# A change to a kernel

A Trainium2 kernel in raw Bass. Each change is traced through the code before it is run; then its result is given, and at the end why.

## The inputs

From the reference program:

~~~python
kernel_name = 'mk_seq_preln_d1_jaxref_r4_9b5737'
~~~

The reference program's inputs, by name, type and shape:

~~~text
L0_attn_x: float32 [8, 1024, 256]
L0_attn_mem: float32 [64, 256]
L0_attn_wq: float32 [256, 256]
L0_attn_wk: float32 [256, 256]
L0_attn_wv: float32 [256, 256]
L0_attn_wo: float32 [256, 256]
L0_attn_w1: float32 [1024, 256]
L0_attn_b1: float32 [1024]
L0_attn_w2: float32 [256, 1024]
L0_attn_b2: float32 [256]
L0_attn_lin1: float32 [256, 256]
L0_attn_lin2: float32 [256, 256]
L0_attn_alpha: float32 []
L0_attn_theta: float32 []
L0_ffn_gate_w: float32 [8, 256]
L0_ffn_gate_b: float32 [8]
L0_ffn_W1: float32 [8, 256, 1024]
L0_ffn_b1: float32 [8, 1024]
L0_ffn_W2: float32 [8, 1024, 256]
L0_ffn_b2: float32 [8, 256]
~~~

## The kernel

This version passes the check below. Parts that the changes do not touch are left out, as marked.

~~~python
import numpy as np
import concourse.bass as bass
from concourse import mybir
from concourse.alu_op_type import AluOpType as ALU
from contextlib import ExitStack
F32 = mybir.dt.float32
F32R = mybir.dt.float32r
BF16 = mybir.dt.bfloat16
I32 = mybir.dt.int32
U16 = mybir.dt.uint16
ACTF = mybir.ActivationFunctionType
AX = mybir.AxisListType
P = 128
B, S, D = 8, 1024, 256
HID = 1024
HEADS, DH = 4, 64
NMEM = 64
NT = B * S
NBLK = NT // P
GRP = 4
NGRP = NBLK // GRP
NPAIR = NBLK // 2
KC = D // P
HC = HID // P
E, TOPK = 8, 2
# ... lines 26 to 32 left out
NPR = 3
T = GRP * P
SIZES = [GRP] * (NBLK // GRP)
NCH = len(SIZES)
NZ = 3
# ... lines 38 to 59 left out
    def at(self, *key):
        n = self.count.get(key if len(key) > 1 else key[0], 0)
        return self.sem, self.base + n * self.step if n else 0
# ... lines 63 to 68 left out
        self.engine, self.seen = engine, {}
    def wait_ge(self, sem, value):
        if value > self.seen.get(sem.num, 0):
            self.engine.wait_ge(sem, value)
            self.seen[sem.num] = value
# ... lines 74 to 85 left out
        self.keys = [sb(f"keys_{k}", [P, KC * 9 * P], F32R) for k in ("h", "l")]
# ... lines 87 to 154 left out
def attention_phase(nc, io, sems, shared, next_xT, next_b1, oT_out):
    with ExitStack() as ctx:
        made = []
        def sb(name, shape, dt=F32):
            return ctx.enter_context(nc.sbuf_tensor(name, shape, dt))
        def ps(name, shape, dt=F32):
            return ctx.enter_context(nc.psum_tensor(name, shape, dt))
        def signal(name, events, step=1):
            made.append(Signal(sems, name, events, step))
            return made[-1]
        pr = [sb(f"prob{i}", [P, HEADS, 2 * P]) for i in range(NPR)]
# ... lines 166 to 169 left out
        neg_half = sb("neg_half", [P, GRP])
# ... lines 171 to 175 left out
        w1h, w1l = shared.w1
# ... lines 177 to 200 left out
        use = bank_order()
        turn = {u: n for n, u in enumerate(use)}
        kinds = {k: [u[1:] for u in use if u[0] == k] for k in ("x", "qk", "v", "o")}
# ... lines 204 to 225 left out
        exp_made, pt_high, av_full = (signal(n, turns) for n in ("exp_made", "pt_high", "av_full"))
        out_full, w1_high, w2T_high = signal("out_full", kinds["o"]), signal("w1_high", range(4)), signal("w2T_high", range(2))
        half_set, rstd_made = signal("half_set", [0]), signal("rstd_made", groups)
        xT_low, prob_made = signal("xT_low", kinds["x"]), signal("prob_made", turns)
# ... lines 230 to 246 left out
        def bank(*u):
            return ps_p[turn[u] % 3]
        def freed(*u):
            n = turn[u] - 3
            if n < 0:
                return half_set.sem, 0
            kind, *key = use[n]
            return {"x": xT_high, "qk": qk_low, "v": v_low, "o": out_full}[kind].at(*key)
# ... lines 255 to 349 left out
        def scalar(e):
# ... lines 351 to 387 left out
            def soft(g):
                p, sm = pr[g % NPR], small[g % NPR]
# ... lines 390 to 436 left out
        def vector(e):
# ... lines 438 to 491 left out
            def maxima(g):
                p, sm, mask = pr[g % NPR], small[g % NPR], place(g)[2]
# ... lines 494 to 504 left out
            def invert(g):
                sm = small[g % NPR]
# ... lines 507 to 551 left out
        def gpsimd(e):
# ... lines 553 to 564 left out
            def normalise(g):
                p, sm = pr[g % NPR], small[g % NPR]
# ... lines 567 to 698 left out
def gradient_banks():
    z = [("z", g, i) for g in range(TILES) for i in range(2)]
    out = [("hT", g, i) for g in range(2) for i in range(2)] + [("pred", 0), ("dT", 0)]
    for p in range(1, PAIRS):
# ... lines 703 to 710 left out
        g1 = [("g1", p - 1, t) for t in range(4)]
# ... lines 712 to 723 left out
def final_part(C):
    return C, len(parts_of(C)) - 1
# ... lines 726 to 731 left out
def gradient_phase(nc, io, sems, shared, halves, g1, g2, b1n, b2n, first_xT, b1_in, oT_out, chunk_in):
    with ExitStack() as ctx:
        made = []
        def sb(name, shape, dt=F32):
            return ctx.enter_context(nc.sbuf_tensor(name, shape, dt))
        def ps(name, shape, dt=F32):
            return ctx.enter_context(nc.psum_tensor(name, shape, dt))
        def signal(name, events, step=1):
            made.append(Signal(sems, name, events, step))
            return made[-1]
# ... lines 742 to 744 left out
        w1h, w1l = shared.w1
        w2Th, w2Tl = shared.w2T()
        w2h, w2l = sb("w2_h", [P, KC, HID], F32R), sb("w2_l", [P, KC, HID], F32R)
# ... lines 748 to 774 left out
        kinds = {k: [u[1:] if len(u) > 2 else u[1] for u in z_use + other_use if u[0] == k]
                 for k in ("z", "hT", "pred", "dT", "dh", "g2", "g1")}
        tiles, pairs = range(TILES), range(PAIRS)
        cols = [slice(0, 512), slice(512, 1024)]
# ... lines 779 to 786 left out
        z_done, hT_done, pred_done, dT_done, dh_done, g2_done, g1_done = (
# ... lines 788 to 801 left out
        xT_low, xn_low = signal("g_xT_low", pairs), signal("g_xn_low", pairs)
        w2_low = signal("w2_low", range(2))
# ... lines 804 to 811 left out
        w2_high = signal("w2_high", range(2))
# ... lines 813 to 817 left out
        def bank(*u):
            return banks[turn[u] % ZBANKS if u[0] == "z" else ZBANKS + turn[u] % (8 - ZBANKS)]
        def freed(*u):
            if u[0] == "z":
                n = turn[u] - ZBANKS
                return rest_made.at(*z_use[n][1:]) if n >= 0 else bits_set.at(turn[u])
            n = turn[u] - (8 - ZBANKS)
            if n < 0:
                return zeroed.sem, 0
            kind, *key = other_use[n]
            return {"hT": hT_low, "pred": dp_made, "dT": dp_low, "dh": dz_half,
                    "g2": g2_added, "g1": g1_added}[kind].at(*key)
# ... lines 830 to 838 left out
        def tensor(e):
# ... lines 840 to 847 left out
            def transpose_h(p, b):
                g = 2 * p + b
                for half in range(2):
                    acc = bank("hT", g, half)
# ... lines 852 to 857 left out
            def predict(p):
                N, acc = blocks_of(p) * P, bank("pred", p)
# ... lines 860 to 870 left out
            def transpose_d(p):
                acc = bank("dT", p)
# ... lines 873 to 886 left out
            def accumulate_w2(p, t):
                n, acc = blocks_of(p), bank("g2", p, t)
# ... lines 889 to 953 left out
        def scalar(e):
            act = Engine(e)
            def round_xT(p):
                N = blocks_of(p) * P
# ... lines 958 to 965 left out
            def seed(n):
                if n < len(z_use):
                    _, g, i = z_use[n]
# ... lines 969 to 1010 left out
            def round_dT(p):
                N = blocks_of(p) * P
# ... lines 1013 to 1103 left out
        def vector(e):
            dve = Engine(e)
            def rest_xT(p):
                N = blocks_of(p) * P
# ... lines 1108 to 1139 left out
            def residual(p):
                s, N, acc = p % 2, blocks_of(p) * P, bank("pred", p)
                dve.wait_ge(*pred_done.at(p))
                dve.wait_ge(*b2_in.at(0))
                dve.wait_ge(*oT_in[s].at(p))
                dve.wait_ge(*dT_done.at(p - 1))
                dve.wait_ge(*dT_low.at(p - 1))
                for m in range(KC):
                    i = e.scalar_tensor_tensor(
                        dpf[:, m, 0:N], acc[:, m * 2 * P:m * 2 * P + N], b2c[:, m:m + 1], oT_f[s][:, m, 0:N],
                        ALU.add, ALU.subtract, accum_out=db2[:, m, p:p + 1])
                i.then_inc(*dp_made(p))
                if p == NPAIR:
                    dve.wait_ge(*dp_made.at(p))
                    dve.wait_ge(*scale_in.at(0))
                    for m in range(KC):
                        i = e.tensor_tensor(dpf[:, m, 0:N], dpf[:, m, 0:N], row_scale[:], ALU.mult)
                    i.then_inc(*mem_scaled(0))
                    dve.wait_ge(*mem_scaled.at(0))
                    for m in range(KC):
                        i = e.tensor_reduce(db2[:, m, p:p + 1], dpf[:, m, 0:N], AX.X, ALU.add)
                    i.then_inc(*mem_scaled(1))
            def rest_dT(p):
                N = blocks_of(p) * P
# ... lines 1164 to 1182 left out
                e.tensor_tensor(dst, bank("g2", p, t)[:], dst, ALU.add).then_inc(*g2_added(p, t))
# ... lines 1184 to 1188 left out
                e.tensor_tensor(dst, bank("g1", p, t)[:], dst, ALU.add).then_inc(*g1_added(p, t))
# ... lines 1190 to 1199 left out
                e.scalar_tensor_tensor(dst, bank("g2", NPAIR, t)[:], rates[:, 3:4], dst, ALU.mult, ALU.add).then_inc(*g2_added(NPAIR, t))
# ... lines 1201 to 1204 left out
                e.scalar_tensor_tensor(dst, bank("g1", NPAIR, t)[:], rates[:, 3:4], dst, ALU.mult, ALU.add).then_inc(*g1_added(NPAIR, t))
# ... lines 1206 to 1427 left out
    for C in range(NCH):
# ... lines 1429 to 1431 left out
def merge_phase(nc, io, sems, shared, routed, halves, g1, g2, b1n, b2n, chunk_in, first_w1, first_w2):
    with ExitStack() as ctx:
        made = []
        def sb(name, shape, dt=F32):
            return ctx.enter_context(nc.sbuf_tensor(name, shape, dt))
        def ps(name, shape, dt=F32):
            return ctx.enter_context(nc.psum_tensor(name, shape, dt))
        def signal(name, events, step=1, new=False):
            made.append(Signal(sems, name, events, step, new))
            return made[-1]
        w1h, w1l = shared.w1
        w2h, w2l = routed.w2
# ... lines 1444 to 1447 left out
        earlier, ones = sb("m_before", [P, P], BF16), sb("m_ones", [P, P], BF16)
        experts = sb("expert_ids", [P, E])
        neg_half = sb("m_neg_half", [P, GRP])
# ... lines 1451 to 1458 left out
        hh, hl = sb("m_hh", [P, HC, T], F32R), sb("m_hl", [P, HC, T], F32R)
        om = sb("memT", [P, KC, T])
        omh, oml = (t[:, 2 * KC * D:2 * KC * D + KC * T].rearrange("p (k t) -> p k t", k=KC) for t in shared.keys)
        ga, gb = sb("gate1", [P, KC, T]), sb("gate2", [P, KC, T])
        x1 = [sb("x1_0", [P, GRP, D]), shared.oT[:].rearrange("p (j d) -> p j d", j=GRP)]
# ... lines 1464 to 1472 stand in the diff
        pos_e, pos = sb("router_pos_e", [P, TOPK, GRP, E]), sb("router_pos", [P, TOPK, GRP])
        keep = sb("router_keep", [P, TOPK, GRP])
        slots, slots2 = sb("router_slot", [P, TOPK, GRP]), sb("router_slot2", [P, TOPK, GRP])
        sidx = routed.slot
        tokens = sb("token_numbers", [P, NBLK])
        ps_z = [ps(f"m_ps_z{i}", [P, T]) for i in range(NZ)]
# ... lines 1479 to 1481 left out
        ps_l, ps_c = ps_s[:, 0:GRP * E], ps_s[:, GRP * E:]
        x_v = io["x"].rearrange("(b p) d -> p b d", p=P)
        x1_v = io["out"].rearrange("(b p) d -> p b d", p=P)
        use = merge_banks()
        turn = {u: n for n, u in enumerate(use)}
        kinds = {k: [u[1:] for u in use if u[0] == k] for k in ("gate1", "gate2", "om")}
        chunks = range(NCH)
# ... lines 1489 to 1497 left out
        z_done = signal("m_z_done", hidden_of)
        gate1_done, gate2_done, om_done = (signal(f"m_{k}_done", kinds[k]) for k in ("gate1", "gate2", "om"))
        merged_T, x2T_done, logits_done = (signal(n, tails) for n in ("merged_T", "x2T_done", "logits_done"))
        counts_done = signal("counts_done", chunks)
        h_made, h_low_last = signal("m_h_made", hidden_of), signal("m_h_low_last", chunks)
        xT_low, oT_low = signal("m_xT_low", chunks[1:]), signal("m_oT_low", chunks)
        lin_low, w2_low = signal("lin_low", range(2)), signal("m_w2_low", range(2))
        om_low = signal("m_om_low", kinds["om"])
        term1 = signal("m_term1", chunks)
# ... lines 1507 to 1514 stand in the diff
        xT_high, oT_high = signal("m_xT_high", chunks[1:]), signal("m_oT_high", chunks)
# ... lines 1516 to 1522 stand in the diff
        rstd_made = signal("m_rstd_made", tails)
        def bank(*u):
            return ps_o[turn[u] % 2]
        def freed(*u):
            n = turn[u] - 2
            if n < 0:
# ... lines 1529 to 1534 stand in the diff
        def low_made(C, t):
            return h_low_last.at(C) if t == HC - 1 else h_low.at(C, t)
        def tensor(e):
            pe = Engine(e)
            def hidden(C, t):
                mc, N = slice(t * P, (t + 1) * P), SIZES[C] * P
                pe.wait_ge(*xT_low.at(C))
                pe.wait_ge(*h_made.at(*earlier_hidden(C, t, NZ)))
                matmul_split(e, ps_z[(HC * C + t) % NZ][:, 0:N], [(w1h[:, k, mc], w1l[:, k, mc]) for k in range(KC)],
                             [(xTh[:, k, 0:N], xTl[:, k, 0:N]) for k in range(KC)]).then_inc(*z_done(C, t))
            def gate1(C):
                (wh, wl), N = lin[0], SIZES[C] * P
                for m in range(KC):
# ... lines 1548 to 1551 left out
                    matmul_split(e, bank("gate1", C, m)[:, 0:N], [(wh[:, k, mc], wl[:, k, mc]) for k in range(KC)],
                                 [(oTh[:, k, 0:N], oTl[:, k, 0:N]) for k in range(KC)]).then_inc(*gate1_done(C, m))
            def gate2(C):
                (wh, wl), N = lin[1], SIZES[C] * P
                for m in range(KC):
                    mc = slice(m * P, (m + 1) * P)
                    pe.wait_ge(*om_low.at(C, 1))
                    pe.wait_ge(*lin_low.at(1))
                    pe.wait_ge(*freed("gate2", C, m))
                    matmul_split(e, bank("gate2", C, m)[:, 0:N], [(wh[:, k, mc], wl[:, k, mc]) for k in range(KC)],
# ... lines 1562 to 1570 stand in the diff
                                     [(omh[:, k, cols], oml[:, k, cols]) for k in range(KC)])
                i.then_inc(*gate2_done(C, n))
            def memory_out(C, m, half):
                mc, ks, N = slice(m * P, (m + 1) * P), range(4 * half, 4 * half + 4), SIZES[C] * P
                for k in ks:
                    pe.wait_ge(*low_made(C, k))
                pe.wait_ge(*w2_low.at(1))
                if half == 0:
                    pe.wait_ge(*freed("om", C, m))
# ... lines 1580 to 1583 left out
            def residual(C, n):
                blocks = parts_of(C)[n]
                pe.wait_ge(*merged.at(C, n))
                pe.wait_ge(*ident_in.at(0))
                pe.wait_ge(*x2T_full.at(*final_part(C - 1)))
                for j in range(blocks.start, blocks.stop):
                    for m in range(KC):
                        i = e.transpose(ps_r[:, j, m * P:(m + 1) * P], ga[:, m, j * P:(j + 1) * P], ident[:])
                i.then_inc(*merged_T(C, n))
# ... lines 1593 to 1600 left out
            def router(C, n):
# ... lines 1602 to 1604 left out
                pe.wait_ge(*placed.at(C - 1, 1))
                for j in range(blocks.start, blocks.stop):
                    for k in range(KC):
# ... lines 1608 to 1614 stand in the diff
                for j in range(SIZES[C] + 1):
                    out = ps_c[:, j * n_hot:(j + 1) * n_hot].rearrange("p (k x) -> p k x", x=E)
                    top_i = min(j, SIZES[C] - 1)
# ... lines 1618 to 1620 left out
            for C in chunks:
                tail, sent = C >= 1, C >= 2
# ... lines 1623 to 1632 left out
                gate1(C)
# ... lines 1634 to 1638 left out
                if tail:
                    transpose_x2(C - 1, 0)
# ... lines 1641 to 1656 stand in the diff
                r = (HC * C + t) % NZ
                act.wait_ge(*z_done.at(C, t))
                e.activation(sig[r][:, 0:SIZES[C] * P], ps_z[r][:, 0:SIZES[C] * P], ACTF.Sigmoid, bias=b1n[:, t:t + 1]).then_inc(*sig_made(C, t))
            def round_hidden(C, t):
                act.wait_ge(*h_made.at(C, t))
                act.wait_ge(*om_done.at(C - 1, 1))
                e.activation(hh[:, t, 0:SIZES[C] * P], hf[(HC * C + t) % NZ][:, 0:SIZES[C] * P], ACTF.Copy).then_inc(*h_high(C, t))
            def gate1(C, m):
                act.wait_ge(*merged_T.at(*final_part(C - 1)))
# ... lines 1666 to 1672 stand in the diff
            def gate2(C):
                act.wait_ge(*merged.at(*final_part(C - 1)))
                for m in range(KC):
                    act.wait_ge(*gate2_done.at(C, m))
                    e.activation(gb[:, m, 0:SIZES[C] * P], bank("gate2", C, m)[:, 0:SIZES[C] * P], ACTF.Sigmoid).then_inc(*gate2_made(C, m))
# ... lines 1678 to 1686 stand in the diff
                act.wait_ge(*chunk_in[C % 2].at(C, final_pair(C)))
                act.wait_ge(*z_done.at(C - 1, HC - 1))
                e.activation(xTh[:, :, 0:SIZES[C] * P], xT_f[C % 2][:, :, 0:SIZES[C] * P], ACTF.Copy).then_inc(*xT_high(C))
            def round_oT(C):
                act.wait_ge(*oT_in[C % 2].at(C, final_pair(C)))
                act.wait_ge(*gate1_done.at(C - 1, 1))
                e.activation(oTh[:, :, 0:SIZES[C] * P], oT[C % 2][:, :, 0:SIZES[C] * P], ACTF.Copy).then_inc(*oT_high(C))
            def round_lin(n):
                act.wait_ge(*lin_in[n].at(0))
                e.activation(lin[n][0][:], lin_f[n][:], ACTF.Copy).then_inc(*lin_high(n))
            def round_w2(k):
                r = slice(4 * k, 4 * k + 4)
                e.activation(w2h[:, r], g2[:, r], ACTF.Copy).then_inc(*w2_high(k))
            def copy_x2T(C, n):
                blocks = parts_of(C)[n]
                dst = x2T[:].rearrange("p m (j t) -> p m j t", t=P)[:, :, blocks]
                src = ps_r[:].rearrange("p j (m t) -> p m j t", m=KC)[:, :, blocks]
                act.wait_ge(*x2T_done.at(C, n))
# ... lines 1705 to 1713 stand in the diff
                hidden(C, 1)
                round_hidden(C, 0)
                if tail:
                    gate2(C - 1)
# ... lines 1718 to 1734 left out
                gate1(C, 0)
                round_hidden(C, 7)
                gate1(C, 1)
                if C == 0:
                    round_lin(1)
# ... lines 1740 to 1745 stand in the diff
                    copy_x2T(C - 1, 0)
# ... lines 1747 to 1766 stand in the diff
                r = (HC * C + t) % NZ
                dve.wait_ge(*sig_made.at(C, t))
                dve.wait_ge(*low_made(*earlier_hidden(C, t, NZ)))
                N = SIZES[C] * P
                e.scalar_tensor_tensor(hf[r][:, 0:N], ps_z[r][:, 0:N], b1n[:, t:t + 1], sig[r][:, 0:N], ALU.add, ALU.mult).then_inc(*h_made(C, t))
            def rest_hidden(C, t):
                dve.wait_ge(*h_high.at(C, t))
                N = SIZES[C] * P
                e.tensor_tensor(hl[:, t, 0:N], hf[(HC * C + t) % NZ][:, 0:N], hh[:, t, 0:N], ALU.subtract).then_inc(*h_low_last(C))
            def first_term(C):
                dve.wait_ge(*gate1_made.at(C, 1))
# ... lines 1778 to 1793 stand in the diff
                e.tensor_tensor(xTl[:, :, 0:N], xT_f[C % 2][:, :, 0:N], xTh[:, :, 0:N], ALU.subtract).then_inc(*xT_low(C))
            def rest_oT(C):
                dve.wait_ge(*oT_high.at(C))
                N = SIZES[C] * P
                e.tensor_tensor(oTl[:, :, 0:N], oT[C % 2][:, :, 0:N], oTh[:, :, 0:N], ALU.subtract).then_inc(*oT_low(C))
            def rest_lin(n):
                dve.wait_ge(*lin_high.at(n))
                e.tensor_tensor(lin[n][1][:], lin_f[n][:], lin[n][0][:], ALU.subtract).then_inc(*lin_low(n))
            def rest_w2(k):
                r = slice(4 * k, 4 * k + 4)
                dve.wait_ge(*w2_high.at(k))
                e.tensor_tensor(w2l[:, r], g2[:, r], w2h[:, r], ALU.subtract).then_inc(*w2_low(k))
            def residual(C, n):
                s, blocks = C % 2, parts_of(C)[n]
                dve.wait_ge(*merged_T.at(C, n))
                dve.wait_ge(*x_in[s].at(C))
                dve.wait_ge(*x1_out[s].at(C - 2))
                dve.wait_ge(*x2_made.at(*final_part(C - 2)))
                e.tensor_tensor(x1[s][:, blocks], ps_r[:, blocks], x_t[s][:, blocks], ALU.add).then_inc(*x1_made(C, n))
# ... lines 1813 to 1828 left out
            def norm_apply(C, n):
# ... lines 1830 to 1833 left out
                for j in range(blocks.start, blocks.stop):
                    i = e.tensor_scalar(z[:, j, 0:D], y[:, j], mv[:, j, 0:1], rstd[:, 1, j:j + 1], ALU.subtract, ALU.mult)
                i.then_inc(*x2_made(C, n))
                dve.wait_ge(*tokens_in.at(0))
                dve.wait_ge(*const_set.at(3))
                e.tensor_copy(z[:, blocks, D], tokens[:, C * GRP + blocks.start:C * GRP + blocks.stop]).then_inc(*numbered(C, n))
            def router(C):
                n, wide = SIZES[C], [P, SIZES[C], E]
# ... lines 1842 to 1882 stand in the diff
                dve.wait_ge(*const_set.at(2))
                dve.wait_ge(*placed.at(C - 1, 7))
                for k in range(TOPK):
                    src = ps_c[:, 0:n * n_hot].rearrange("p (j k x) -> p j k x", k=TOPK, x=E)[:, :, k]
                    i = e.tensor_tensor(pos_e[:, k, 0:n], src, counts[:, k].unsqueeze(1).broadcast_to(wide), ALU.add)
                i.then_inc(*placed(C, 0))
                dve.wait_ge(*placed.at(C, 0))
                e.tensor_tensor(counts[:], counts[:], ps_c[:, n * n_hot:(n + 1) * n_hot].rearrange("p (k x) -> p k x", x=E),
                                ALU.add).then_inc(*placed(C, 1))
                e.tensor_tensor(pos_e[:, :, 0:n], pos_e[:, :, 0:n], hot[:, :, 0:n], ALU.mult).then_inc(*placed(C, 2))
                dve.wait_ge(*placed.at(C, 2))
                e.tensor_reduce(pos[:, :, 0:n], pos_e[:, :, 0:n], AX.X, ALU.add).then_inc(*placed(C, 3))
                dve.wait_ge(*placed.at(C, 3))
                e.tensor_scalar(keep[:, :, 0:n], pos[:, :, 0:n], float(CAP), None, ALU.is_lt).then_inc(*placed(C, 4))
                e.scalar_tensor_tensor(slots[:, :, 0:n], idf[:, :, 0:n], float(CAP), pos[:, :, 0:n], ALU.mult, ALU.add).then_inc(*placed(C, 5))
                dve.wait_ge(*placed.at(C, 4))
                e.tensor_scalar(slots2[:, :, 0:n], keep[:, :, 0:n], -OUTSIDE, OUTSIDE, ALU.mult, ALU.add).then_inc(*placed(C, 6))
                dve.wait_ge(*placed.at(C, 6))
                for k in range(TOPK):
# ... lines 1902 to 1913 stand in the diff
                    second_term(C - 1, 0)
                hidden(C, 2)
                if tail:
                    merge(C - 1, 0)
# ... lines 1918 to 1924 stand in the diff
                        rest_oT(0)
                    if (C, t) == (0, 4):
                        rest_lin(0)
                    if (C, t) == (0, 5):
                        rest_w2(0)
                hidden(C, 6)
                if C == 0:
                    rest_w2(1)
# ... lines 1933 to 1942 left out
                if tail:
                    norm_stats(C - 1, 0)
                    norm_apply(C - 1, 0)
                if C + 1 < NCH:
                    rest_xT(C + 1)
# ... lines 1948 to 1959 stand in the diff
            for n in range(2):
                residual(NCH - 1, n)
# ... lines 1962 to 1979 stand in the diff
                pool.wait_ge(*h_high.at(C, t))
                N = SIZES[C] * P
                e.tensor_tensor(hl[:, t, 0:N], hf[(HC * C + t) % NZ][:, 0:N], hh[:, t, 0:N], ALU.subtract).then_inc(*h_low(C, t))
            def root(C, n):
                blocks = parts_of(C)[n]
                pool.wait_ge(*var_made.at(C, n))
                pool.wait_ge(*const_set.at(1))
                e.tensor_tensor(rstd[:, 1, blocks], rstd[:, 0, blocks], neg_half[:, blocks], ALU.pow).then_inc(*rstd_made(C, n))
# ... lines 1988 to 2056 left out
def expert_phase(nc, io, sems, shared, routed, s1, s2, w1_in, w2_in):
    with ExitStack() as ctx:
        made = []
        def sb(name, shape, dt=F32):
            return ctx.enter_context(nc.sbuf_tensor(name, shape, dt))
        def ps(name, shape, dt=F32):
            return ctx.enter_context(nc.psum_tensor(name, shape, dt))
        def signal(name, events, step=1, new=False):
            made.append(Signal(sems, name, events, step, new))
            return made[-1]
        ident, b1 = routed.ident, sb("e_b1", [P, E, HC])
        b2 = sb("e_b2", [P, E, D])
        w1h, w1l = shared.w1
        w2h, w2l = routed.w2
# ... lines 2071 to 2079 left out
        ps_z = [ps(f"e_ps_z{i}", [P, 2, 512]) for i in range(2)]
# ... lines 2081 to 2086 left out
        ups = [(i, t) for i in rounds for t in range(HC)]
        halves_of = [(i, k) for i in rounds for k in range(2)]
# ... lines 2089 to 2091 left out
        slots_in = [signal(f"slots_in{i}", range(i or 2, ROUNDS, 2), 16) for i in range(2)]
        first_in = [signal(f"first_slots_in{b}", [0], 16) for b in range(SB)]
        rows_in, rows_out = (signal(n, rows_of, 16, new=True) for n in ("token_rows_in", "token_rows_out"))
# ... lines 2095 to 2101 stand in the diff
        xT_high, h_full = signal("e_xT_high", groups_of), signal("e_h_full", ups)
        cleared = signal("e_cleared", [0])
        def before(i, t, n):
            return ups[HC * i + t - n] if HC * i + t >= n else (-1, 0)
        def final_group(i):
            return i, len(groups[i]) - 1
# ... lines 2108 to 2117 left out
        def tensor(e):
            pe = Engine(e)
            def transpose_slots(i, n):
                bs, out = groups[i][n], slots_bank(i, n)
                pe.wait_ge(*slots_in[i % 2].at(i))
                if i:
                    pe.wait_ge(*(xT_low.at(i, n - 1) if n else xT_low.at(*final_group(i - 1))))
# ... lines 2125 to 2127 left out
                    for m in range(KC):
                        x = e.transpose(out[:, (a * KC + m) * P:(a * KC + m + 1) * P], xs[i % 2][:, b, m * P:(m + 1) * P], ident[:])
# ... lines 2130 to 2139 stand in the diff
                x.then_inc(*up_done(i, t))
            def down(i, b, half):
                rows_b, ks, out = slice(b * P, (b + 1) * P), range(4 * half, 4 * half + 4), turn(i, b)
# ... lines 2143 to 2146 left out
                pe.wait_ge(*w2_low.at(i, half))
                x = matmul_split(e, out, [(hh[:, k, rows_b], hl[:, k, rows_b]) for k in ks],
# ... lines 2149 to 2154 stand in the diff
                for t in range(HC):
                    up(i, t)
# ... lines 2157 to 2201 left out
        def vector(e):
            dve = Engine(e)
            def rest_w1(i):
                for k in range(KC):
                    dve.wait_ge(*w1_high.at(i, k))
# ... lines 2207 to 2213 stand in the diff
                dve.wait_ge(*slots_in[i % 2].at(i))
                if i == 0:
# ... lines 2216 to 2218 left out
                e.tensor_scalar(empty[:], x[:, :, D], 0.0, OUTSIDE, ALU.is_equal, ALU.mult).then_inc(*empty_made(i))
                dve.wait_ge(*empty_made.at(i))
                dve.wait_ge(*rows_out.at(i - 2, SB - 1))
                e.scalar_tensor_tensor(token[i % 2][:], x[:, :, D], -1.0, empty[:], ALU.add, ALU.add).then_inc(*token_made(i))
# ... lines 2223 to 2229 left out
            def up(i, t):
# ... lines 2231 to 2235 left out
                e.tensor_tensor(hl[:, t], h[:], hh[:, t], ALU.subtract).then_inc(*h_low(i, t))
            def add_bias(i, b):
# ... lines 2238 to 2240 left out
                e.scalar_tensor_tensor(rows[:, b], b2[:, i % E], prob[i % 2][:, b:b + 1], rows[:, b],
                                       ALU.mult, ALU.add).then_inc(*rows_made(i, b))
            def weigh(i, b):
                dve.wait_ge(*y_done.at(i, b))
# ... lines 2245 to 2250 stand in the diff
            for i in rounds:
                for t in range(HC):
                    up(i, t)
                    if i and t in (1, 3):
                        rest_w2(i, t // 2)
# ... lines 2256 to 2258 left out
                weigh(i, 0)
# ... lines 2260 to 2334 left out
def build(nc, io):
# ... lines 2336 to 2339 left out
    with ExitStack() as ctx:
        def sb(name, shape, dt=F32):
            return ctx.enter_context(nc.sbuf_tensor(name, shape, dt))
        sems = Semaphores(nc, ctx)
        shared = Shared(sb)
# ... lines 2345 to 2349 left out
        g1, g2 = sb("new_w1T", [P, KC, HID]), sb("new_w2T", [P, HC, D])
        b1n, b2n = sb("new_b1", [P, HC]), sb("new_b2", [P, KC])
# ... lines 2352 to 2399 left out
~~~

## The check

Each version is built for the chip and then run in the instruction-level simulator with its race detector on. The run must end, and the outputs must be finite and agree with the reference within bounds. A version can fail by a data race, a semaphore race, a deadlock, NaN or inf, wrong values, a read of memory that it has not written, or a refusal by the build. The simulator fills memory that was never written with NaN and refuses most reads of bytes that still belong to an earlier tile. The race detector takes semaphore waits and drains, with what follows from them, as order. Queue order serves between TensorE's matmuls and transposes, except in the row-tile case below; on another engine it does not order a compute instruction's write after an earlier compute instruction's read, whatever the distance. It also counts as data races, when nothing orders them, two engines on one PSUM bank and 32-partition quadrant, reads included; two matmuls from different row tiles of one tiling mode into one bank and quadrant; and two Pool instructions in which different Q7 cores both read or both write the same 16 partitions, the cores being counted from each operand's start partition. A wait on an engine's compute instruction covers its earlier compute instructions. Most reads of SBUF or PSUM bytes last written under another tensor's name are refused, padding included.

## Change 1, to the kernel above

~~~diff
--- before.py
+++ after.py
@@ -1464,9 +1464,10 @@
         x2 = routed.rows
         x2T = sb("xn2T", [P, KC, T])
         stats, mv, rstd = sb("m_stats", [P, GRP, 6]), sb("m_mv", [P, GRP, 2]), sb("m_rstd", [P, 2, GRP])
-        lg, pr = sb("logits", [P, GRP, E]), sb("router_probs", [P, GRP, E])
-        mx, sm = sb("router_max", [P, GRP]), sb("router_sum", [P, 2, GRP])
-        top = sb("router_top", [P, GRP, 8])
+        lg, below, pr = sb("logits", [P, GRP, E]), sb("logits_below", [P, GRP, E + TOPK]), sb("router_probs", [P, GRP, E + TOPK])
+        sm = sb("router_sum", [P, 2, GRP])
+        top, top_p = sb("router_top", [P, GRP, 8]), sb("router_top_p", [P, GRP, TOPK])
+        spare = sb("m_spare", [P, 1])
         idx = sb("router_idx", [P, GRP, 8], mybir.dt.uint32)
         idf = sb("router_idf", [P, TOPK, GRP])
         hot = sb("router_hot", [P, TOPK, GRP, E], BF16)
@@ -1507,8 +1508,10 @@
         term2, merged, x1_made = (signal(f"m_{n}", tails) for n in ("term2", "merged", "x1_made"))
         stat_made, aggr_made, var_made, x2_made, numbered = (
             signal(f"m_{n}", tails) for n in ("stat", "aggr", "var", "x2", "numbered"))
-        lg_made, lg_max, lg_shifted = (signal(f"m_{n}", chunks) for n in ("lg", "lg_max", "lg_shifted"))
-        chosen = signal("m_chosen", [(C, n) for C in chunks for n in range(7)])
+        lg_made, lg_top = (signal(f"m_{n}", chunks) for n in ("lg", "lg_top"))
+        shifted = signal("m_shifted", [(C, n) for C in chunks for n in range(2)])
+        chosen = signal("m_chosen", [(C, n) for C in chunks for n in range(3)])
+        weighed = signal("m_weighed", [(C, n) for C in chunks for n in range(3)])
         placed = signal("m_placed", [(C, n) for C in chunks for n in range(8)])
         earlier_made = signal("earlier_made", [0])
         sig_made, h_high = signal("m_sig_made", hidden_of), signal("m_h_high", hidden_of)
@@ -1516,7 +1519,7 @@
         lin_high, w2_high = signal("lin_high", range(2)), signal("m_w2_high", range(2))
         gate1_made, gate2_made = signal("gate1_made", kinds["gate1"]), signal("gate2_made", kinds["gate2"])
         om_high = signal("m_om_high", kinds["om"])
-        e_w1_high, e_w2_high = signal("m_e_w1_high", range(KC)), signal("m_e_w2_high", range(2))
+        e_w1_high = signal("m_e_w1_high", range(KC))
         x2T_full, exp_made = signal("x2T_full", tails), signal("m_exp_made", chunks)
         const_set = signal("m_const_set", range(4))
         h_low = signal("m_h_low", [(C, t) for C, t in hidden_of if t < HC - 1])
@@ -1529,6 +1532,8 @@
                 return const_set.sem, 0
             kind, *key = use[n]
             return {"gate1": gate1_made, "gate2": gate2_made, "om": om_high}[kind].at(*key)
+        def part_bank(n):
+            return ps_z[n]
         def earlier_hidden(C, t, n):
             i = HC * C + t - n
             return hidden_of[i] if i >= 0 else (-1, 0)
@@ -1562,9 +1567,9 @@
                                  [(omh[:, k, 0:N], oml[:, k, 0:N]) for k in range(KC)]).then_inc(*gate2_done(C, m))
             def gate2_part(C, n):
                 (wh, wl), cols = lin[1], columns(parts_of(C)[n])
-                acc = bank("gate2", C, n)[:].rearrange("p (m t) -> p m t", m=KC)
+                acc = part_bank(n)[:].rearrange("p (m t) -> p m t", m=KC)
                 pe.wait_ge(*om_low.at(C, 1))
-                pe.wait_ge(*freed("gate2", C, n))
+                pe.wait_ge(*h_made.at(C, HC - 1))
                 for m in range(KC):
                     mc = slice(m * P, (m + 1) * P)
                     i = matmul_split(e, acc[:, m], [(wh[:, k, mc], wl[:, k, mc]) for k in range(KC)],
@@ -1608,7 +1613,7 @@
                         i = e.matmul(ps_l[:, j * E:(j + 1) * E], x2T[:, k, j * P:(j + 1) * P], gate[:, k], start=k == 0, stop=k == KC - 1)
                 i.then_inc(*logits_done(C, n))
             def dispatch(C):
-                pe.wait_ge(*chosen.at(C, 6))
+                pe.wait_ge(*chosen.at(C, 2))
                 pe.wait_ge(*earlier_made.at(0))
                 pe.wait_ge(*const_set.at(0))
                 pe.wait_ge(*lg_made.at(C))
@@ -1641,16 +1646,23 @@
                 memory_out(C, 1, 1)
                 if tail:
                     router(C - 1, 0)
+            def keep_busy(n):
+                for _ in range(n):
+                    e.matmul(ps_z[2][:], shared.keys[0][:, 0:P], shared.keys[0][:, 0:512], start=True, stop=True)
             for n in range(2):
                 gate2_part(NCH - 1, n)
-            for n in range(2):
-                residual(NCH - 1, n)
             dispatch(NCH - 2)
+            residual(NCH - 1, 0)
+            keep_busy(2)
+            residual(NCH - 1, 1)
+            keep_busy(12)
             for n in range(2):
                 transpose_x2(NCH - 1, n)
             for n in range(2):
                 router(NCH - 1, n)
+            keep_busy(4)
             dispatch(NCH - 1)
+            keep_busy(32)
         def scalar(e):
             act = Engine(e)
             def hidden(C, t):
@@ -1666,7 +1678,7 @@
                 act.wait_ge(*gate1_done.at(C, m))
                 e.activation(ga[:, m, 0:SIZES[C] * P], bank("gate1", C, m)[:, 0:SIZES[C] * P], ACTF.Sigmoid).then_inc(*gate1_made(C, m))
             def gate2_part(C, n):
-                acc = bank("gate2", C, n)[:].rearrange("p (m t) -> p m t", m=KC)
+                acc = part_bank(n)[:].rearrange("p (m t) -> p m t", m=KC)
                 act.wait_ge(*merged.at(*final_part(C - 1)))
                 act.wait_ge(*gate2_done.at(C, n))
                 e.activation(gb[:, :, columns(parts_of(C)[n])], acc, ACTF.Sigmoid).then_inc(*gate2_made(C, n))
@@ -1678,9 +1690,10 @@
             def memory_out(C, m):
                 N, acc = SIZES[C] * P, bank("om", C, m)
                 act.wait_ge(*om_done.at(C, m))
-                act.wait_ge(*term2.at(*final_part(C - 1)))
-                act.wait_ge(*om_low.at(C - 1, m))
-                e.activation(om[:, m, 0:N], acc[:, 0:N], ACTF.Identity, bias=b2n[:, m:m + 1])
+                if C < NCH - 1:
+                    act.wait_ge(*term2.at(*final_part(C - 1)))
+                    act.wait_ge(*om_low.at(C - 1, m))
+                    e.activation(om[:, m, 0:N], acc[:, 0:N], ACTF.Identity, bias=b2n[:, m:m + 1])
                 act.wait_ge(*gate2_done.at(C - 1, 1))
                 e.activation(omh[:, m, 0:N], acc[:, 0:N], ACTF.Identity, bias=b2n[:, m:m + 1]).then_inc(*om_high(C, m))
             def round_xT(C):
@@ -1705,9 +1718,9 @@
                 act.wait_ge(*logits_done.at(*final_part(C - 1)))
                 e.activation(dst, src, ACTF.Copy).then_inc(*x2T_full(C, n))
             def exponent(C):
-                act.wait_ge(*lg_shifted.at(C))
-                act.wait_ge(*chosen.at(C - 1, 4))
-                e.activation(pr[:, 0:SIZES[C]], lg[:, 0:SIZES[C]], ACTF.Exp).then_inc(*exp_made(C))
+                act.wait_ge(*shifted.at(C, 1))
+                act.wait_ge(*weighed.at(C - 1, 2))
+                e.activation(pr[:, 0:SIZES[C]], below[:, 0:SIZES[C]], ACTF.Exp).then_inc(*exp_made(C))
             for C in chunks:
                 tail = C >= 1
                 hidden(C, 0)
@@ -1740,6 +1753,11 @@
                 if C + 1 < NCH:
                     round_xT(C + 1)
                 memory_out(C, 0)
+                if C == NCH - 1:
+                    for k in range(KC):
+                        act.wait_ge(*first_w1.at(0))
+                        act.wait_ge(*z_done.at(NCH - 1, HC - 1))
+                        e.activation(w1h[:, k], g1[:, k], ACTF.Copy).then_inc(*e_w1_high(k))
                 if C + 1 < NCH:
                     round_oT(C + 1)
                 if tail:
@@ -1747,20 +1765,18 @@
                 memory_out(C, 1)
                 if tail:
                     exponent(C - 1)
+            act.wait_ge(*const_set.at(1))
+            e.activation(spare[:], neg_half[:, 0:1], ACTF.Sigmoid)
             for n in range(2):
                 gate2_part(NCH - 1, n)
-            for k in range(KC):
-                act.wait_ge(*first_w1.at(0))
-                act.wait_ge(*z_done.at(NCH - 1, HC - 1))
-                e.activation(w1h[:, k], g1[:, k], ACTF.Copy).then_inc(*e_w1_high(k))
-            for n in range(2):
-                copy_x2T(NCH - 1, n)
-            exponent(NCH - 1)
             for k in range(2):
                 r = slice(4 * k, 4 * k + 4)
                 act.wait_ge(*first_w2.at(0))
                 act.wait_ge(*om_done.at(NCH - 1, 1))
-                e.activation(w2h[:, r], g2[:, r], ACTF.Copy).then_inc(*e_w2_high(k))
+                e.activation(w2h[:, r], g2[:, r], ACTF.Copy)
+            for n in range(2):
+                copy_x2T(NCH - 1, n)
+            exponent(NCH - 1)
         def vector(e):
             dve = Engine(e)
             def hidden(C, t):
@@ -1778,16 +1794,27 @@
                 e.tensor_tensor(ga[:], ga[:], oT[C % 2][:], ALU.mult).then_inc(*term1(C))
             def second_term(C, n):
                 cols = columns(parts_of(C)[n])
-                dve.wait_ge(*gate2_made.at(C, n if C == NCH - 1 else 1))
-                e.tensor_tensor(gb[:, :, cols], gb[:, :, cols], om[:, :, cols], ALU.mult).then_inc(*term2(C, n))
+                if C < NCH - 1:
+                    dve.wait_ge(*gate2_made.at(C, 1))
+                    e.tensor_tensor(gb[:, :, cols], gb[:, :, cols], om[:, :, cols], ALU.mult).then_inc(*term2(C, n))
+                    return
+                dve.wait_ge(*gate2_made.at(C, n))
+                for m in range(KC):
+                    i = e.scalar_tensor_tensor(gb[:, m, cols], bank("om", C, m)[:, cols], b2n[:, m:m + 1], gb[:, m, cols], ALU.add, ALU.mult)
+                i.then_inc(*term2(C, n))
             def merge(C, n):
                 cols = columns(parts_of(C)[n])
                 dve.wait_ge(*term1.at(C))
                 dve.wait_ge(*term2.at(C, n))
                 e.tensor_tensor(ga[:, :, cols], ga[:, :, cols], gb[:, :, cols], ALU.add).then_inc(*merged(C, n))
             def rest_om(C, m):
+                N = SIZES[C] * P
                 dve.wait_ge(*om_high.at(C, m))
-                e.tensor_tensor(oml[:, m, 0:SIZES[C] * P], om[:, m, 0:SIZES[C] * P], omh[:, m, 0:SIZES[C] * P], ALU.subtract).then_inc(*om_low(C, m))
+                if C < NCH - 1:
+                    e.tensor_tensor(oml[:, m, 0:N], om[:, m, 0:N], omh[:, m, 0:N], ALU.subtract).then_inc(*om_low(C, m))
+                else:
+                    e.scalar_tensor_tensor(oml[:, m, 0:N], bank("om", C, m)[:, 0:N], b2n[:, m:m + 1], omh[:, m, 0:N],
+                                           ALU.add, ALU.subtract).then_inc(*om_low(C, m))
             def rest_xT(C):
                 dve.wait_ge(*xT_high.at(C))
                 N = SIZES[C] * P
@@ -1842,41 +1869,47 @@
                 src = ps_l.rearrange("p (j x) -> p j x", x=E)
                 dve.wait_ge(*logits_done.at(*final_part(C)))
                 dve.wait_ge(*gate_b_in.at(0))
-                dve.wait_ge(*lg_shifted.at(C - 1))
+                dve.wait_ge(*chosen.at(C - 1, 0))
+                dve.wait_ge(*shifted.at(C - 1, 0))
                 e.tensor_tensor(lg[:, 0:n], src[:, 0:n], gate_b[:].unsqueeze(1).broadcast_to(wide), ALU.add).then_inc(*lg_made(C))
                 dve.wait_ge(*lg_made.at(C))
-                e.tensor_reduce(mx[:, 0:n], lg[:, 0:n], AX.X, ALU.max).then_inc(*lg_max(C))
-                dve.wait_ge(*lg_max.at(C))
+                dve.wait_ge(*shifted.at(C - 1, 1))
+                for j in range(n):
+                    i = e.max(top[:, j], lg[:, j])
+                i.then_inc(*lg_top(C))
+            def shift(C):
+                n, best = SIZES[C], top[:, 0:SIZES[C], 0:1]
+                dve.wait_ge(*lg_top.at(C))
                 dve.wait_ge(*exp_made.at(C - 1))
-                e.tensor_tensor(lg[:, 0:n], lg[:, 0:n], mx[:, 0:n].unsqueeze(2).broadcast_to(wide), ALU.subtract).then_inc(*lg_shifted(C))
-            def choose(C):
-                n, wide = SIZES[C], [P, SIZES[C], E]
+                e.tensor_tensor(below[:, 0:n, 0:E], lg[:, 0:n], best.broadcast_to([P, n, E]), ALU.subtract).then_inc(*shifted(C, 0))
+                e.tensor_tensor(below[:, 0:n, E:], top[:, 0:n, 0:TOPK], best.broadcast_to([P, n, TOPK]), ALU.subtract).then_inc(*shifted(C, 1))
+            def weigh(C):
+                n = SIZES[C]
                 dve.wait_ge(*exp_made.at(C))
-                e.tensor_reduce(sm[:, 0, 0:n], pr[:, 0:n], AX.X, ALU.add).then_inc(*chosen(C, 0))
-                dve.wait_ge(*chosen.at(C, 0))
-                e.reciprocal(sm[:, 1, 0:n], sm[:, 0, 0:n]).then_inc(*chosen(C, 1))
-                dve.wait_ge(*chosen.at(C, 1))
-                e.tensor_tensor(pr[:, 0:n], pr[:, 0:n], sm[:, 1, 0:n].unsqueeze(2).broadcast_to(wide), ALU.mult).then_inc(*chosen(C, 2))
-                dve.wait_ge(*chosen.at(C, 2))
+                e.tensor_reduce(sm[:, 0, 0:n], pr[:, 0:n, 0:E], AX.X, ALU.add).then_inc(*weighed(C, 0))
+                dve.wait_ge(*weighed.at(C, 0))
+                e.reciprocal(sm[:, 1, 0:n], sm[:, 0, 0:n]).then_inc(*weighed(C, 1))
+                dve.wait_ge(*weighed.at(C, 1))
                 dve.wait_ge(*placed.at(C - 1, 7))
-                for j in range(n):
-                    i = e.max(top[:, j], pr[:, j])
-                i.then_inc(*chosen(C, 3))
+                e.tensor_tensor(top_p[:, 0:n], pr[:, 0:n, E:], sm[:, 1, 0:n].unsqueeze(2).broadcast_to([P, n, TOPK]),
+                                ALU.mult).then_inc(*weighed(C, 2))
             def choose_experts(C):
                 n, wide = SIZES[C], [P, SIZES[C], E]
-                dve.wait_ge(*chosen.at(C, 3))
+                dve.wait_ge(*lg_top.at(C))
                 for j in range(n):
-                    i = e.max_index(idx[:, j], top[:, j], pr[:, j])
-                i.then_inc(*chosen(C, 4))
-                dve.wait_ge(*chosen.at(C, 4))
-                e.tensor_copy(idf[:, :, 0:n], idx[:, 0:n, 0:TOPK].rearrange("p j k -> p k j")).then_inc(*chosen(C, 5))
-                dve.wait_ge(*chosen.at(C, 5))
+                    i = e.max_index(idx[:, j], top[:, j], lg[:, j])
+                i.then_inc(*chosen(C, 0))
+                dve.wait_ge(*chosen.at(C, 0))
+                dve.wait_ge(*placed.at(C - 1, 5))
+                e.tensor_copy(idf[:, :, 0:n], idx[:, 0:n, 0:TOPK].rearrange("p j k -> p k j")).then_inc(*chosen(C, 1))
+                dve.wait_ge(*chosen.at(C, 1))
                 dve.wait_ge(*experts_in.at(0))
                 dve.wait_ge(*counts_done.at(C - 1))
+                dve.wait_ge(*placed.at(C - 1, 2))
                 for k in range(TOPK):
                     i = e.tensor_tensor(hot[:, k, 0:n], experts[:].unsqueeze(1).broadcast_to(wide),
                                         idf[:, k, 0:n].unsqueeze(2).broadcast_to(wide), ALU.is_equal)
-                i.then_inc(*chosen(C, 6))
+                i.then_inc(*chosen(C, 2))
             def dispatch(C):
                 n, wide = SIZES[C], [P, SIZES[C], E]
                 dve.wait_ge(*counts_done.at(C))
@@ -1902,12 +1935,11 @@
                     dve.wait_ge(*routed.landed(k, C - 2))
                 e.tensor_tensor(sidx[C % 2][:, :, 0:n], slots[:, :, 0:n], slots2[:, :, 0:n], ALU.add)
                 dve.wait_ge(*const_set.at(3))
-                e.tensor_tensor(x2[C % 3][:, 0:n, D + 1:D + 1 + TOPK], top[:, 0:n, 0:TOPK],
+                dve.wait_ge(*weighed.at(C, 2))
+                e.tensor_tensor(x2[C % 3][:, 0:n, D + 1:D + 1 + TOPK], top_p[:, 0:n],
                                 keep[:, :, 0:n].rearrange("p k j -> p j k"), ALU.mult).then_inc(*placed(C, 7))
             for C in chunks:
                 tail, sent = C >= 1, C >= 2
-                if tail:
-                    first_term(C - 1)
                 hidden(C, 0)
                 hidden(C, 1)
                 if tail:
@@ -1918,7 +1950,7 @@
                 for t in (3, 4, 5):
                     hidden(C, t)
                     if sent and t == 3:
-                        choose(C - 2)
+                        weigh(C - 2)
                     if sent and t == 4:
                         choose_experts(C - 2)
                     if (C, t) == (0, 3):
@@ -1948,12 +1980,16 @@
                 rest_om(C, 0)
                 if C + 1 < NCH:
                     rest_oT(C + 1)
+                first_term(C)
+                if C == NCH - 1:
+                    for k in range(KC):
+                        dve.wait_ge(*e_w1_high.at(k))
+                        e.tensor_tensor(w1l[:, k], g1[:, k], w1h[:, k], ALU.subtract)
                 rest_om(C, 1)
                 if tail:
                     router(C - 1)
-            choose(NCH - 2)
+                    shift(C - 1)
             choose_experts(NCH - 2)
-            first_term(NCH - 1)
             for n in range(2):
                 second_term(NCH - 1, n)
                 merge(NCH - 1, n)
@@ -1962,18 +1998,13 @@
                 norm_stats(NCH - 1, n)
             for n in range(2):
                 norm_apply(NCH - 1, n)
+            weigh(NCH - 2)
             dispatch(NCH - 2)
             router(NCH - 1)
-            choose(NCH - 1)
             choose_experts(NCH - 1)
+            shift(NCH - 1)
+            weigh(NCH - 1)
             dispatch(NCH - 1)
-            for k in range(KC):
-                dve.wait_ge(*e_w1_high.at(k))
-                e.tensor_tensor(w1l[:, k], g1[:, k], w1h[:, k], ALU.subtract)
-            for k in range(2):
-                r = slice(4 * k, 4 * k + 4)
-                dve.wait_ge(*e_w2_high.at(k))
-                e.tensor_tensor(w2l[:, r], g2[:, r], w2h[:, r], ALU.subtract)
         def gpsimd(e):
             pool = Engine(e)
             def rest_hidden(C, t):
@@ -2095,7 +2126,7 @@
         xT_done, up_done, y_done = signal("e_xT_done", groups_of), signal("up_done", ups), signal("e_y_done", rows_of)
         rows_made = signal("e_rows_made", rows_of)
         empty_made, token_made, prob_made = (signal(n, rounds) for n in ("empty_made", "token_made", "prob_made"))
-        w1_low, w2_low = signal("e_w1_low", halves_of[2:]), signal("e_w2_low", halves_of[2:])
+        w1_low, w2_low = signal("e_w1_low", halves_of[2:]), signal("e_w2_low", halves_of)
         xT_low, h_high, h_low = signal("e_xT_low", groups_of), signal("e_h_high", ups), signal("e_h_low", ups)
         y_made = signal("y_made", rows_of)
         w1_high, w2_high = signal("e_w1_high", halves_of[2:]), signal("e_w2_high", halves_of[2:])
@@ -2130,10 +2161,10 @@
                 x.then_inc(*xT_done(i, n))
             def up(i, t):
                 mc, out = slice(t * P, (t + 1) * P), ps_z[t % 2]
-                pe.wait_ge(*xT_low.at(*final_group(i)))
                 pe.wait_ge(*w1_low.at(i, KC - 1))
                 pe.wait_ge(*h_full.at(*before(i, t, 2)))
                 for s in range(2):
+                    pe.wait_ge(*xT_low.at(*((0, 1) if (i, s) == (0, 0) else final_group(i))))
                     cols = slice(s * HALF, (s + 1) * HALF)
                     x = matmul_split(e, out[:, s, 0:HALF], [(w1h[:, k, mc], w1l[:, k, mc]) for k in range(KC)],
                                      [(xh[:, k, cols], xl[:, k, cols]) for k in range(KC)])
@@ -2149,6 +2180,8 @@
                                  [(w2h[:, k], w2l[:, k]) for k in ks], half == 0, half == 1)
                 if half:
                     x.then_inc(*y_done(i, b))
+            for _ in range(8):
+                e.matmul(ps_z[0][:, 0], w1h[:, 0, 0:P], w1h[:, 0, 0:512], start=True, stop=True)
             for n in range(len(groups[0])):
                 transpose_slots(0, n)
             for i in rounds:
@@ -2207,7 +2240,8 @@
                     e.tensor_tensor(w1l[:, k], s1[:, k], w1h[:, k], ALU.subtract).then_inc(*w1_low(i, k))
             def rest_w2(i, k):
                 r = slice(4 * k, 4 * k + 4)
-                dve.wait_ge(*w2_high.at(i, k))
+                if i:
+                    dve.wait_ge(*w2_high.at(i, k))
                 e.tensor_tensor(w2l[:, r], s2[:, r], w2h[:, r], ALU.subtract).then_inc(*w2_low(i, k))
             def slot_tokens(i):
                 x = xs[i % 2]
@@ -2245,6 +2279,8 @@
                 dve.wait_ge(*rows_made.at(i, b))
                 dve.wait_ge(*rows_out.at(i - 1, SB - 1))
                 e.scalar_tensor_tensor(ys[:, b], turn(i, b), prob[i % 2][:, b:b + 1], rows[:, b], ALU.mult, ALU.add).then_inc(*y_made(i, b))
+            for k in range(2):
+                rest_w2(0, k)
             for n in range(len(groups[0])):
                 rest_slots(0, n)
             slot_tokens(0)
~~~

### Trace

1. The hunks, in order.
 - Tiles: `lg`; new `below` [P,4,10]; `pr` widened to [P,4,10]; `mx` gone; new `top_p` and `spare`.
 - Signals: `lg_top`, `shifted`(2), `chosen`(3), `weighed`(3); `lg_max`, `lg_shifted` and `e_w2_high` gone.
 - `part_bank(n)` is `ps_z[n]`; PE and ScalarE `gate2_part` use it.
 - PE `dispatch` waits `chosen(C,2)`; the PE tail is reordered, with `keep_busy` into `ps_z[2]`.
 - ScalarE: `memory_out` skips `om` at C=15; `exponent` reads `below`; the w1 rounding moves into chunk 15; a spare Sigmoid is added; w2 rounding comes before `copy_x2T`.
 - VectorE: `second_term` and `rest_om` read PSUM at C=15; `router`, `shift`, `weigh` and `choose_experts` are rewritten; `first_term` comes earlier; the w1 rest moves; the w2 rest leaves.
 - Expert phase: `w2_low` covers round 0, `rest_w2(0,k)` is added, eight filler matmuls are added, and `up` has a split wait.

2. `part_bank`. NCH=16, HC=8, NZ=3: hidden (15,5), (15,6), (15,7) have indices 125, 126, 127, so banks 2, 0, 1. `gate2_part` writes banks 0 and 1 after `pe.wait_ge(*h_made.at(C, HC - 1))`. VectorE makes h_made(15,7) last, after waiting each `sig_made`, so both engines' reads of all three banks are over. Each accumulator is 2×256 fp32, one bank. Closed, and it also frees bank 2 for `keep_busy`.

3. `keep_busy` reads `shared.keys[0][:, 0:512]`. Who wrote it, and does anything write it meanwhile? `omh` lies at 2*KC*D = 1024 to 2047 of `keys[0]`, so it does not touch 0:512. The room below 1024 fits two `lin` pairs of 512 columns, and `round_lin` writes `lin[n][0]` at C=0; the definition of `lin` is left out. `keys` is one named F32R tensor from the earlier phases in any case. No printed line writes those columns in the tail. The output is [128,512] fp32, one bank, start and stop set. ScalarE or VectorE never reads bank 2 again, and TensorE's writes there, all from one row tile, are ordered among themselves.

4. Does `om` of chunk 15 survive in PSUM until `second_term`? ScalarE takes gate2(14), gate1(15,0), gate1(15,1), om(15,0), om(15,1) in that order, so with `turn % 2` the two om turns lie in different banks if `merge_banks`, left out, follows that order. The next turns, gate2(15,·), no longer write `ps_o`. VectorE's `rest_om(15,m)` waits `om_high(15,m)`, after ScalarE's last read of that bank; `second_term` comes after both. While VectorE reads om(15,0), PE and ScalarE are in om(15,1): another bank. Each `scalar_tensor_tensor` has one PSUM tensor input, an SBUF pointer scalar and one SBUF tensor, which the Trainium skill's PSUM page allows (at most one PSUM tensor input).

5. The waits removed with `om`: does `omh(15,m)` overwrite what `rest_om(14,m)` reads? `act.wait_ge(*gate2_done.at(C - 1, 1))` stays, and PE's gate2(14) waited `om_low(14,1)`, which covers (14,0). The same chain frees `oml` for VectorE through `om_high`. Closed.

6. Router buffers, trip C.
 - `lg`: written after `chosen(C-1,0)` (max_index) and `shifted(C-1,0)`; the max read is covered because `choose_experts(C-1)` waited `lg_top(C-1)`.
 - `top`: written after `shifted(C-1,1)` and the same `chosen`.
 - `below`: both writes follow `exp_made(C-1)`; together they fill columns 0:8 and 8:10, all that Exp reads.
 - `pr`: `exponent` waits `weighed(C-1,2)`, past both readers.
 - `top_p`: written after `placed(C-1,7)`, read after `weighed(C,2)`.
 At C=0 the keys (-1,·) give value 0.

7. `sm` and the choice buffers. `sm[:,0]` is rewritten after the reciprocal, which `weighed.at(C-1,1)` covered. `sm[:,1]` is rewritten after `exp_made(C)`, and ScalarE had waited `weighed(C-1,2)`. `idf` waits `placed(C-1,5)`; its older reader in `hot` is covered by `counts_done(C-1)`, waited in `dispatch(C-1)`. `idx` is covered by `chosen(C-1,1)`. `hot` waits `counts_done(C-1)` and `placed(C-1,2)`. Closed.

8. Values. Exp of the two best logits minus the best, divided by the sum over 8, is the same top-two probability as before; max_index on logits gives the same order because softmax is monotone. `pr[:, 0:n, 0:E]` keeps the two additional columns out of the sum.

9. Loop order for deadlock, trip C=5. VectorE: weigh(3) at t=3 needs exp_made(3), at the end of ScalarE's chunk 4; choose_experts(3) at t=4; router(4), shift(4) at the end; ScalarE's exponent(4) needs shifted(4,1) and weighed(3,2). `first_term(5)` waits gate1_made(5,1), which stands before om_high(5,0) on ScalarE, already waited by `rest_om(5,0)`. No cycle. `term1` still has 16 increments, 0 to 15.

10. The tail.
 - PE: gate2_part, dispatch(14) needs chosen(14,2), which VectorE makes first after the loop. residual(15,n) needs merged(15,n), made from gate2_made(15,n). transpose_x2 needs norm_apply, before VectorE's weigh(14).
 - PE router(15) needs placed(14,1), from VectorE dispatch(14), which needs counts_done(14): already issued.
 - VectorE router(15), choose_experts(15), shift(15); ScalarE exponent(15); weigh(15), dispatch(15) with counts_done(15) from chosen(15,2).
 It runs through. In the bank shared by `ps_l` and `ps_c`, PE dispatch waits `lg_made` and PE router waits `placed(C-1,1)`.

11. Early w1. ScalarE rounds w1h after `z_done(15,7)`, so no hidden matmul still reads it; VectorE writes w1l after `e_w1_high(k)`, which carries that order. Could `first_w1` arrive only after something later in this chunk? Its DMA is left out. No printed instruction of this phase reads `g1` before the rounding, so nothing printed makes a cycle.

12. w2. `w2h` is rounded after `om_done(15,1)`. The rest now runs in the expert phase as `rest_w2(0,k)`; `down` waits `w2_low(i, half)`, which now has entries for round 0, so PE waits for it. Does round 1's load overwrite `s2` first? Its wait is left out. A wait written as `w2_low.at(i - 1, ...)` becomes real for round 0 because the event list was extended. The next rounding of w2h would follow y_done(0,·), itself behind w2_low(0,1), if it waits on it; that line is left out too.

13. Filler in the expert phase: `ps_z[0][:, 0]` is 512 fp32, one bank; w1h was written in the merge phase. The phases' boundary is left out. Later PE writes there are in queue order.

14. Split wait in `up`: at (0, s=0) PE waits only xT_low(0,1). Are columns 0 to HALF covered? One bank holds 512 columns, so a group of KC=2 halves fits two blocks; two such groups cover 512 columns, and HALF is at most 512. The definition of `groups[0]` is left out; smaller first groups could leave a column unordered, as could a slots bank shared with `ps_z[0]`. At s=1 and for i≥1 the full wait remains.

15. Weighing. Every printed hazard closes. The riskiest new access is VectorE's read of the om banks in `second_term`, closed by `om_high` and by `part_bank` taking gate2(15) away from `ps_o`. What remains is unseen, such as `groups[0]` and the round-1 load of `s2`, either of which could show as a data race. The forecast is that the version passes.

Verdict before the run: it passes the check (chance of passing: 77 in 100).

### Result

The version passed the check. It also gave the right result on a Trainium2 chip.

## Why change 1 passed

A near version failed with a data race:

~~~text
PsumBankConflict: PSUM bank conflict (core 0): DVE READ(m_ps_o0) and the earlier Activation READ(m_ps_o0) both use PSUM bank 3, partitions 0-31, and nothing orders them: the earlier instruction is Activation instruction #1446 and engine DVE is only synchronized with Activation instructions through #1445.
Prior Instruction I-22060 : ACT Activation out=[dt.float32@memT_set:[[1024, 128], [1, 512]]] in=[dt.float32@m_ps_o0_set:[[512, 128], [1, 512]], dt.float32@new_b2_set:[[2, 128], [1, 1]], 1, 0] func=ActivationFunctionType.Identity  update:S[b_made_62]++1
[cut]
~~~

From that version to this one (the hunks that bear on the fault; 6 others are left out):

~~~diff
--- before.py
+++ after.py
@@ -1689,8 +1691,10 @@
                 N, acc = SIZES[C] * P, bank("om", C, m)
                 act.wait_ge(*om_done.at(C, m))
+                if C < NCH - 1:
+                    act.wait_ge(*term2.at(*final_part(C - 1)))
+                    act.wait_ge(*om_low.at(C - 1, m))
+                    e.activation(om[:, m, 0:N], acc[:, 0:N], ACTF.Identity, bias=b2n[:, m:m + 1])
                 act.wait_ge(*gate2_done.at(C - 1, 1))
                 e.activation(omh[:, m, 0:N], acc[:, 0:N], ACTF.Identity, bias=b2n[:, m:m + 1]).then_inc(*om_high(C, m))
-                act.wait_ge(*term2.at(*final_part(C - 1)))
-                e.activation(om[:, m, 0:N], acc[:, 0:N], ACTF.Identity, bias=b2n[:, m:m + 1]).then_inc(*om_full(C, m))
             def round_xT(C):
                 act.wait_ge(*chunk_in[C % 2].at(C, final_pair(C)))
@@ -1802,6 +1811,9 @@
                 N = SIZES[C] * P
                 dve.wait_ge(*om_high.at(C, m))
-                e.scalar_tensor_tensor(oml[:, m, 0:N], bank("om", C, m)[:, 0:N], b2n[:, m:m + 1], omh[:, m, 0:N],
-                                       ALU.add, ALU.subtract).then_inc(*om_low(C, m))
+                if C < NCH - 1:
+                    e.tensor_tensor(oml[:, m, 0:N], om[:, m, 0:N], omh[:, m, 0:N], ALU.subtract).then_inc(*om_low(C, m))
+                else:
+                    e.scalar_tensor_tensor(oml[:, m, 0:N], bank("om", C, m)[:, 0:N], b2n[:, m:m + 1], omh[:, m, 0:N],
+                                           ALU.add, ALU.subtract).then_inc(*om_low(C, m))
             def rest_xT(C):
                 dve.wait_ge(*xT_high.at(C))
~~~

The weak point is chunk 15, where VectorE begins reading the om banks that ScalarE also reads. The PSUM skill page makes two engines on one bank and quadrant a collision, reads against reads included.

What keeps it right is the place of `om_high`. In the passing `memory_out`, the only ScalarE read of the om bank at C=15 is the `omh` activation that carries `.then_inc(*om_high(C, m))`. For earlier chunks the `om` activation comes before it, and `rest_om` subtracts from SBUF `om`. `dve.wait_ge(*om_high.at(C, m))` therefore covers every ScalarE read of that bank.

The near version raised `om_high` on the `omh` activation, and only then issued a second read, `e.activation(om[:, m, 0:N], acc[:, 0:N], ...)`. Its `rest_om` read `bank("om", C, m)` after `om_high` alone. The message fits: the prior instruction I-22060 reads `m_ps_o0` and writes `memT`, as #1446, while DVE is synchronized only through #1445, likely the `omh` activation. The DVE instruction is cut; it is likely the `scalar_tensor_tensor` in `rest_om`. The passing version has no `om` read after `om_high`: for earlier chunks it comes before the `omh` activation, and at C=15 it is gone.

The trace in hindsight. The forecast was right. Step 4 decided it: "`rest_om(15,m)` waits `om_high(15,m)`, after ScalarE's last read of that bank". That holds because no `om` read follows the `omh` activation that raises `om_high`. The bank indices 125, 126, 127 giving 2, 0, 1 and the `omh` range 1024 to 2047 recount correctly.

Step 3 guessed at `lin`. Step 4 relied on the unprinted `merge_banks`, steps 11 and 12 on the unprinted DMA waits, step 13 on the phase boundary and step 14 on `groups[0]` and HALF. The pass settles those doubts for the simulated run.

To carry over. When a second engine starts reading a PSUM bank, check that its wait covers the first engine's last access to that bank before it, reads included, and not only the access that made the needed value.
